# A change to a kernel

A Trainium2 kernel in Tile for eight cores. Each change is traced through the code before it is run; then its result is given, and at the end why.

## The inputs

From the reference program:

~~~python
kernel_name = 'mk_conv_preact_d2_conv_nchw256_f8a961'
~~~

The reference program's inputs, by name, type and shape, before any split over the cores:

~~~text
x: bfloat16 [4, 256, 64, 64]
L0_conv_Wq: bfloat16 [256, 256]
L0_conv_Wk: bfloat16 [256, 256, 2, 2]
L0_conv_Wv: bfloat16 [256, 256, 2, 2]
L0_conv_rel_h: bfloat16 [1, 8, 32, 1, 32]
L0_conv_rel_w: bfloat16 [1, 8, 32, 32, 1]
L1_conv_w_qkv: bfloat16 [768, 256]
L1_conv_b_qkv: bfloat16 [768]
L1_conv_w_pe: bfloat16 [256, 1, 7, 7]
L1_conv_b_pe: bfloat16 [256]
L1_conv_w_proj: bfloat16 [256, 256]
L1_conv_b_proj: bfloat16 [256]
~~~

## The kernel

This version passes the check below.

~~~python
from collections import deque
import concourse.masks as masks
from concourse import bass, mybir
BF = mybir.dt.bfloat16
F32 = mybir.dt.float32
I32 = mybir.dt.int32
ACT = mybir.ActivationFunctionType
ALU = mybir.AluOpType
AX = mybir.AxisListType
RG = [list(range(8))]
SCALE = 32 ** -0.5
GN_EPS = 1e-5
VW = 34
PADW = 70
VROWS = 23
def input_shard_spec():
    return {
        "x": ("core_a", None, ("core_b", "hbm"), None),
        "L0_conv_rel_w": (None, None, None, ("core_b", "hbm"), None),
    }
class Unit:
    def __init__(self, layer, b):
        self.layer, self.b = layer, b
        self.K = self.q = self.V = None
class Kernel:
    def __init__(self, tc, ins, outs, sb, pp):
        self.tc, self.nc, self.ins, self.outs = tc, tc.nc, ins, outs
        self.sb, self.pp = sb, pp
        self.out_step = 0
        self.chains = []
        self.seq = 0
        self.step = 0
        self.used = {"bg": -9, "cv": -9}
        self.conv_open = False
        self.cols = 0.0
    def t(self, shape, dtype, name, bufs=1, tag=None):
        return self.sb.tile(shape, dtype, name=name, tag=tag or name, bufs=bufs)
    def bank_for(self):
        names = ["bg"] if self.conv_open else ["bg", "cv"]
        name = min(names, key=lambda n: self.used[n])
        return name if self.used[name] <= self.step - 2 else None
    def bg(self, shape=(128, 512), dtype=F32):
        names = ["bg"] if self.conv_open else ["bg", "cv"]
        name = min(names, key=lambda n: self.used[n])
        self.used[name] = self.step
        return self.bgp.tile(list(shape), dtype, name=name, tag=name)
    def mark(self):
        for name in ("bg", "cv"):
            if self.used[name] >= self.step - 3:
                self.used[name] = self.step
    def mm(self, out, lhsT, rhs, start, stop, rows=128):
        n = 1
        for d in rhs.shape[1:]:
            n *= d
        self.cols += n * rows / 128
        self.nc.tensor.matmul(out, lhsT=lhsT, rhs=rhs, start=start, stop=stop)
    def tr(self, out, src):
        self.cols += 128
        self.nc.tensor.transpose(out, src, self.ident[:])
    def setup(self):
        nc, ins = self.nc, self.ins
        pid = nc.partition_id()
        self.quad0 = (pid // 4) * 4
        why = "the core index is below 8"
        def slot(v, lo, hi):
            return nc.s_assert_within(v, lo, hi, skip_runtime_bounds_check_because=why)
        self.turn_slot = [None]
        for p in range(1, 4):
            x = pid - self.quad0 + p
            self.turn_slot.append(slot(self.quad0 + x - (x // 4) * 4, 0, 7))
        top = pid * ((pid + 3) // 4 - pid // 4)
        self.top_slot = slot(top, 0, 7)
        bot = (pid + 2) + (9 - (pid + 2)) * ((pid + 1) // 4 - pid // 4)
        self.bot_slot = slot(bot, 2, 9)
        self.xs = [self.t([128, 2, 1024], BF, f"xs{b}") for b in range(2)]
        raw = self.t([128, 2 * 4 * 1400], BF, "big")
        wk = raw[:, 0:2048].rearrange("p (o c) -> p o c", o=2)
        wv = raw[:, 2048:4096].rearrange("p (o c) -> p o c", o=2)
        wq = raw[:, 4096:4608].rearrange("p (o c) -> p o c", o=2)
        wp = raw[:, 4608:5120].rearrange("p (o c) -> p o c", o=2)
        wqkv = raw[:, 5120:6656].rearrange("p (o c) -> p o c", o=6)
        self.raw = (wqkv, wp)
        self.xload(0, 0)
        self.xload(0, 1)
        nc.sync.dma_start(out=wq, in_=ins["L0_conv_Wq"].rearrange("(o p) c -> p o c", p=128))
        nc.sync.dma_start(out=wk, in_=ins["L0_conv_Wk"].rearrange("(o p) c a b -> p o (c a b)", p=128))
        nc.sync.dma_start(out=wv, in_=ins["L0_conv_Wv"].rearrange("(o p) c a b -> p o (c a b)", p=128))
        self.relh = self.t([128, 2, 32], BF, "relh")
        self.relw = self.t([128, 2, 8], BF, "relw")
        nc.sync.dma_start(
            out=self.relh[:],
            in_=ins["L0_conv_rel_h"].rearrange("z h d i j -> (z h d i) j").rearrange("(o p) j -> p o j", p=128),
        )
        nc.sync.dma_start(
            out=self.relw[:],
            in_=ins["L0_conv_rel_w"].rearrange("z h d i j -> (z h d) (i j)").rearrange("(o p) i -> p o i", p=128),
        )
        tiny = self.t([128, 2], F32, "tiny")
        nc.vector.memset(tiny[:], 1.0)
        nc.scalar.activation(tiny[:, 0:1], tiny[:, 1:2], ACT.Sqrt)
        self.tiny = tiny
        self.ident = self.t([128, 128], BF, "ident")
        masks.make_identity(nc, self.ident[:])
        self.G = self.t([128, 128], F32, "G")
        nc.gpsimd.memset(self.G[:], 1.0 / 32.0)
        g3 = self.G[:].rearrange("p (b c) -> p b c", b=16)
        nc.gpsimd.affine_select(out=g3, in_=g3, compare_op=ALU.is_ge, fill=0.0, base=0, pattern=[[-8, 16], [0, 8]], channel_multiplier=1)
        nc.gpsimd.affine_select(out=g3, in_=g3, compare_op=ALU.is_ge, fill=0.0, base=7, pattern=[[8, 16], [0, 8]], channel_multiplier=-1)
        self.WkT = [self.t([128, 4, 256], BF, f"WkT{c}") for c in range(2)]
        self.WvT = [self.t([128, 4, 256], BF, f"WvT{c}") for c in range(2)]
        self.WqT = self.t([128, 2, 256], BF, "WqT")
        self.WpT = self.t([128, 2, 256], BF, "WpT")
        self.WqkvT = self.t([128, 2, 3, 256], BF, "WqkvT")
        sv = self.gn_stats(self.xs[0])
        ev = self.gn_gather(sv)
        for cc in range(2):
            for o in range(2):
                if cc + o == 0:
                    ps = self.hp.tile([128, 512], BF, name="h", tag="h")
                self.tr(ps[:, cc * 256 + o * 128 : cc * 256 + o * 128 + 128], wq[:, o, cc * 128 : cc * 128 + 128])
        nc.scalar.copy(self.WqT[:].rearrange("p c o -> p (c o)"), ps[:])
        self.conv_w(self.WkT, wk, [nc.scalar.copy] * 4)
        self.wv = wv
        return ev
    def conv_w(self, dst, src, copies):
        for i in range(4):
            cc, t0 = i // 2, i % 2 * 2
            ps = self.hp.tile([128, 512], BF, name="h", tag="h")
            for tap in (t0, t0 + 1):
                for o in range(2):
                    c0 = (tap - t0) * 256 + o * 128
                    self.tr(ps[:, c0 : c0 + 128], src[:, o, :].rearrange("p (c t) -> p c t", t=4)[:, cc * 128 : cc * 128 + 128, tap])
            copies[i](dst[cc][:, t0 : t0 + 2, :].rearrange("p t o -> p (t o)"), ps[:])
    def setup_late(self, gate):
        nc, ins = self.nc, self.ins
        wqkv, wp = self.raw
        gt = self.t([128, 4], F32, "gate")
        nc.sync.dma_start(out=gt[:], in_=gate)
        self.xload(1, 0)
        self.xload(1, 1)
        nc.sync.dma_start(out=wqkv, in_=ins["L1_conv_w_qkv"].rearrange("(o p) c -> p o c", p=128))
        nc.sync.dma_start(out=wp, in_=ins["L1_conv_w_proj"].rearrange("(o p) c -> p o c", p=128))
        self.bqkv16 = self.t([128, 3, 2], BF, "bqkv16")
        self.bmisc16 = self.t([128, 2, 2], BF, "bmisc16")
        self.wst = self.t([128, 8, 2, 7], BF, "wst")
        nc.gpsimd.memset(self.wst[:], 0.0)
    def load_small(self):
        nc, ins = self.nc, self.ins
        for h in range(8):
            nc.sync.dma_start(
                out=self.bqkv16[32 * (h % 4) : 32 * (h % 4) + 32, :, h // 4],
                in_=ins["L1_conv_b_qkv"][96 * h : 96 * h + 96].rearrange("(t d) -> d t", t=3),
            )
        nc.sync.dma_start(out=self.bmisc16[:, 0, :], in_=ins["L1_conv_b_pe"].rearrange("(o p) -> p o", p=128))
        nc.sync.dma_start(out=self.bmisc16[:, 1, :], in_=ins["L1_conv_b_proj"].rearrange("(o p) -> p o", p=128))
        wpe = ins["L1_conv_w_pe"].rearrange("(j c) z y x -> c (j z) y x", c=32)
        for s in range(4):
            for g in range(2):
                if 4 * g + s < 7:
                    nc.sync.dma_start(out=self.wst[s : s + 125 : 4, :, g, :], in_=wpe[:, :, 4 * g + s, :])
    def xload(self, b, c):
        self.nc.sync.dma_start(
            out=self.xs[b][:, c, :],
            in_=self.ins["x"][b, c * 128 : (c + 1) * 128].rearrange("p h w -> p (h w)"),
        )
    def setup_l1(self):
        nc = self.nc
        wqkv, wp = self.raw
        def qkvw(cc):
            def f():
                bank = self.bg((128, 1024), BF)
                for o in range(6):
                    self.tr(bank[:, o * 128 : o * 128 + 128], wqkv[:, o, cc * 128 : cc * 128 + 128])
                nc.vector.tensor_copy(
                    self.WqkvT[:, cc].rearrange("p t (h d) -> p t h d", d=32),
                    bank[:, 0:768].rearrange("p (h t d) -> p t h d", t=3, d=32),
                )
            return f
        def projw():
            bank = self.bg((128, 1024), BF)
            for cc in range(2):
                for o in range(2):
                    self.tr(bank[:, cc * 256 + o * 128 : cc * 256 + o * 128 + 128], wp[:, o, cc * 128 : cc * 128 + 128])
            nc.vector.tensor_copy(self.WpT[:].rearrange("p c o -> p (c o)"), bank[:, 0:512])
        def biases():
            self.bqkv = self.t([128, 3, 2], F32, "bqkv")
            nc.vector.tensor_copy(self.bqkv[:], self.bqkv16[:])
            self.bmisc = self.t([128, 2, 2], F32, "bmisc")
            nc.vector.tensor_copy(self.bmisc[:], self.bmisc16[:])
            self.bcat = self.t([128, 2], F32, "bcat")
            nc.vector.tensor_add(self.bcat[:], self.bqkv[:, 2, :], self.bmisc[:, 0, :])
            self.m32 = self.t([128, 32], BF, "m32")
            with nc.allow_low_precision(reason="sum of one 1 and three 0"):
                nc.vector.tensor_reduce(self.m32[:], self.ident[:].rearrange("p (c s) -> p c s", s=4), axis=AX.X, op=ALU.add)
            self.Wc = self.t([128, 2, 14, 4, 32], BF, "Wc")
        def wc(o, j):
            return lambda: nc.vector.tensor_tensor(
                self.Wc[:, o, :, j, :],
                self.m32[:].unsqueeze(1).to_broadcast([128, 14, 32]),
                self.wst[:, o * 4 + j].rearrange("p g x -> p (g x)").unsqueeze(2).to_broadcast([128, 14, 32]),
                op=ALU.mult,
            )
        items = [(10, None, self.load_small), (400, "b", qkvw(0)), (400, "b", qkvw(1)), (300, "b", projw), (10, None, biases)]
        for o in range(2):
            for j in range(4):
                items += [(10, None, wc(o, j)), 1]
        self.chain(3, items, 12)
    def allgather(self, dst, src):
        with self.tc.collective(replica_groups=RG, shared_outs=[dst], sems=1) as cc:
            (recv,) = cc.sems
            cc.remote_dma_broadcast_einops(dst, src, remote_sem=recv, repeat="R p f -> S p R f")
            cc.wait_inc(recv, 16, acquire=[dst])
    def gn_stats(self, src, st=None):
        nc = self.nc
        sv = self.t([128, 2, 2], F32, "gsv", 2)
        m2 = self.t([128, 2], F32, "gm2", 2)
        given = st is not None
        if not given:
            st = self.t([128, 2, 2, 6], F32, "gst", 2)
        for c in range(2):
            if not given:
                for h in range(2):
                    nc.vector.bn_stats(out=st[:, c, h, :], in_=src[:, c, h * 512 : (h + 1) * 512])
        for c in range(2):
            nc.vector.bn_aggr(out=sv[:, c, :], in_=st[:, c])
        nc.vector.tensor_mul(m2[:], sv[:, :, 0], sv[:, :, 0])
        nc.vector.tensor_add(sv[:, :, 1], sv[:, :, 1], m2[:])
        return sv
    def gn_gather(self, sv):
        ev = self.t([128, 8, 4], F32, "gev", 2)
        self.allgather(ev[:], sv[:].rearrange("p c s -> p (c s)"))
        return ev
    def gn_scale(self, ev, act=False):
        nc = self.nc
        red = self.t([128, 4], F32, "gred", 2)
        nc.vector.tensor_reduce(
            red[:], ev[:, bass.ds(self.quad0, 4), :].rearrange("p r f -> p f r"), axis=AX.X, op=ALU.add
        )
        ps = self.hp.tile([128, 512], F32, name="h", tag="h") if act else self.bg()
        nc.tensor.matmul(ps[:, 0:4], lhsT=self.G[:], rhs=red[:], start=True, stop=True)
        if act:
            self.conv_w(self.WvT, self.wv, [lambda d, s: self.late.append((d, s))] * 4)
        gs = self.t([128, 2, 2], F32, "ggs", 2)
        nc.vector.tensor_copy(gs[:].rearrange("p c s -> p (c s)"), ps[:, 0:4])
        mean, e2 = gs[:, :, 0], gs[:, :, 1]
        v = self.t([128, 2], F32, "gv", 2)
        y = self.t([128, 2], F32, "gy", 2)
        a = self.t([128, 2], F32, "ga", 2)
        nb = self.t([128, 2], F32, "gnb", 2)
        nc.vector.tensor_mul(a[:], mean, mean)
        nc.vector.scalar_tensor_tensor(v[:], e2, GN_EPS, a[:], op0=ALU.add, op1=ALU.subtract)
        if act:
            nc.scalar.activation(a[:], v[:], ACT.Sqrt)
            nc.vector.reciprocal(y[:], a[:])
        else:
            ii = self.t([128, 2], I32, "gii", 2)
            nc.vector.tensor_single_scalar(ii[:], v[:].bitcast(I32), 1, op=ALU.arith_shift_right)
            nc.vector.tensor_scalar(y[:].bitcast(I32), ii[:], -1.0, 1597463007.0, ALU.mult, ALU.add)
            for _ in range(3):
                nc.vector.tensor_mul(a[:], y[:], y[:])
                nc.vector.scalar_tensor_tensor(a[:], a[:], -0.5, v[:], op0=ALU.mult, op1=ALU.mult)
                nc.vector.scalar_tensor_tensor(y[:], a[:], 1.5, y[:], op0=ALU.add, op1=ALU.mult)
        nc.vector.scalar_tensor_tensor(nb[:], mean, -1.0, y[:], op0=ALU.mult, op1=ALU.mult)
        return red, y, nb
    def gn_apply(self, src, scale, nb):
        xn = self.t([128, 2, 1024], BF, "xn")
        for c in range(2):
            self.nc.vector.tensor_scalar(xn[:, c, :], src[:, c, :], scale[:, c : c + 1], nb[:, c : c + 1], ALU.mult, ALU.add)
        return xn
    def gn_apply_taps(self, src, scale, nb, act=False):
        nc = self.nc
        xt = [self.t([128, 4, 256], BF, f"xt{c}", 2) for c in range(2)]
        for c in range(2):
            v = src[:, c, :].rearrange("p (i a j b) -> p a i j b", i=8, a=2, j=32, b=2)
            for a in range(2):
                dst = xt[c][:, 2 * a : 2 * a + 2, :].rearrange("p b (i j) -> p i j b", i=8)
                if act and (c, a) == (1, 1):
                    nc.scalar.activation(dst, v[:, a], ACT.Identity, bias=nb[:, c : c + 1], scale=scale[:, c : c + 1])
                else:
                    nc.vector.tensor_scalar(dst, v[:, a], scale[:, c : c + 1], nb[:, c : c + 1], ALU.mult, ALU.add)
        return xt
    def l0_k(self, xt, u, o, ps, part=None):
        for cc in (0, 1) if part is None else (part,):
            for tap in range(4):
                self.mm(
                    ps, self.WkT[cc][:, tap, o * 128 : o * 128 + 128], xt[cc][:, tap, :], (cc, tap) == (0, 0), (cc, tap) == (1, 3)
                )
        if part != 0:
            self.nc.vector.tensor_tensor(u.kq[o][:], ps, self.pos[o][:].rearrange("p i j -> p (i j)"), op=ALU.add)
    def l0_send(self, u, what, o):
        src = (u.kq, u.vq)[what][o]
        ev = self.t([128, 8, 256], BF, "lev", 4)
        u.ev[what, o] = ev
        self.allgather(ev[:], src[:] if what == 0 else src[:].rearrange("p k f -> p (k f)"))
    def l0_take(self, u, what, o):
        ev = u.ev[what, o]
        for p in range(1, 4):
            src = ev[:, bass.ds(self.turn_slot[p], 1), :]
            if what == 0:
                self.nc.vector.tensor_copy(u.K[o][:, p * 256 : p * 256 + 256], src.rearrange("p s k -> p (s k)"))
            else:
                self.nc.vector.tensor_copy(
                    u.V[o][:, 2 * p : 2 * p + 2, :, 0:32], src.rearrange("p s (k h d) -> p (s k) h d", k=2, h=4)
                )
    def l0_v(self, xt, u, o, ps, part=None):
        for k in (0, 1) if part is None else (part,):
            n = 0
            for cc in range(2):
                for tap in range(4):
                    self.mm(
                        ps[:, k, :], xt[cc][:, tap, k * 128 : k * 128 + 128], self.WvT[cc][:, tap, o * 128 : o * 128 + 128],
                        n == 0, n == 7,
                    )
                    n += 1
        if part != 0:
            self.nc.vector.tensor_copy(u.vq[o][:], ps)
            self.nc.vector.tensor_copy(u.V[o][:, 0:2, :, 0:32], u.vq[o][:].rearrange("p k (h d) -> p k h d", h=4))
    def new_v(self, u):
        u.V = [self.t([128, 8, 4, VW], BF, f"V{o}", 2) for o in range(2)]
        for o in range(2):
            self.nc.gpsimd.memset(u.V[o][:, :, :, 32:VW], 1.0)
    def l0_q(self, xt, u, o, a, ps, act=False):
        for cc in range(2):
            self.mm(
                ps,
                self.WqT[:, cc, o * 128 : o * 128 + 128],
                xt[cc][:, 2 * a : 2 * a + 2, :].rearrange("p b k -> p (b k)"),
                cc == 0,
                cc == 1,
            )
        dst = u.q[o][:].rearrange("p (i a j b) -> p a b i j", i=8, a=2, j=32, b=2)[:, a]
        src = ps.rearrange("p (b i j) -> p b i j", b=2, i=8)
        if act:
            self.nc.scalar.copy(dst, src)
        else:
            self.nc.vector.tensor_copy(dst, src)
    def new_qk(self, u):
        u.q = [self.t([128, 1024], BF, f"q{o}", 2) for o in range(2)]
        u.K = [self.t([128, 1024], BF, f"K{o}", 2) for o in range(2)]
    def new_l0(self, u):
        u.kq = [self.t([128, 256], BF, f"kq{o}", 2) for o in range(2)]
        u.vq = [self.t([128, 2, 128], BF, f"vq{o}", 2) for o in range(2)]
        u.ev = {}
        u.ready = 0
        self.new_qk(u)
        self.new_v(u)
    def l0_items(self, u, box, o):
        bank = {}
        def k(part):
            def f():
                if part == 0:
                    bank["k"] = self.bg()[:, 0:256]
                self.l0_k(box["xt"], u, o, bank["k"], part)
                self.mark()
                if part:
                    self.l0_send(u, 0, o)
            return f
        def v(part):
            def f():
                if part == 0:
                    bank["v"] = self.bg((128, 2, 128))[:]
                self.l0_v(box["xt"], u, o, bank["v"], part)
                self.mark()
                if part:
                    self.l0_send(u, 1, o)
            return f
        def q(a):
            return lambda: self.l0_q(box["xt"], u, o, a, self.bg()[:])
        def take():
            self.l0_take(u, 0, o)
            self.l0_take(u, 1, o)
            u.ready += 1
        work = [(530, "b", k(0)), (530, None, k(1)), (530, "b", v(0)), (530, None, v(1)), (530, "b", q(0)), (530, "b", q(1))]
        return work + [5, (10, None, take)]
    def proj_rows(self, out, WT, col0, xn, half, bias):
        ps = self.bg()[:]
        for cc in range(2):
            self.mm(ps, WT(cc)[:, col0 : col0 + 128], xn[:, cc, half * 512 : half * 512 + 512], cc == 0, cc == 1)
        src = ps if len(out.shape) == 2 else ps.rearrange("p (r w) -> p r w", w=out.shape[-1])
        self.nc.vector.tensor_scalar(out, src, bias, None, ALU.add)
    def chain(self, prio, items, delay=0):
        self.chains.append([prio, self.seq, self.step + delay, deque(items)])
        self.seq += 1
    def allowed(self, item):
        kind = item[1]
        if kind == "b" and self.bank_for() is None:
            return False
        if kind == "c" and self.used["cv"] > self.step - 2:
            return False
        return len(item) < 4 or item[3]()
    def run_bg(self, budget):
        while True:
            pick = None
            for ch in sorted(self.chains, key=lambda c: (c[0], c[1])):
                while ch[3] and isinstance(ch[3][0], int) and ch[2] <= self.step:
                    ch[2] = self.step + ch[3].popleft()
                if ch[3] and ch[2] <= self.step and self.allowed(ch[3][0]):
                    pick = ch
                    break
            self.chains = [c for c in self.chains if c[3]]
            if pick is None or budget - pick[3][0][0] < -400:
                return budget
            item = pick[3].popleft()
            item[2]()
            budget -= item[0]
        return budget
    def drain_bg(self, pred):
        while pred() and self.chains:
            self.step += 1
            self.run_bg(600)
    def prep_l0(self, u):
        box = {}
        def stats():
            box["ev"] = self.gn_gather(self.gn_stats(self.xs[u.b]))
        def norm():
            _, scale, nb = self.gn_scale(box["ev"])
            box["xt"] = self.gn_apply_taps(self.xs[u.b], scale, nb)
            self.new_l0(u)
        self.chain(1, [(10, None, stats), 6, (60, "b", norm), 6] + self.l0_items(u, box, 0) + self.l0_items(u, box, 1), 9)
    def prep_l1(self, u, x1, st):
        nc = self.nc
        u.x1 = x1
        u.done = 0
        box = {}
        u.cat = self.t([128, 2, 1024], BF, "cat", 2)
        u.have = {}
        u.ready = 0
        u.conv_left = 4
        u.halo_step = 10**6
        def stats():
            box["ev"] = self.gn_gather(self.gn_stats(x1, st))
        def norm():
            _, scale, nb = self.gn_scale(box["ev"])
            box["xn"] = self.gn_apply(x1, scale, nb)
            self.new_qk(u)
            self.new_v(u)
            u.vp = self.t([128, 2, VROWS * PADW], BF, "vpad", 2)
            nc.gpsimd.memset(u.vp[:], 0.0)
        def vt(o, half):
            def f():
                dst = u.vp[:, o, :].rearrange("p (r w) -> p r w", w=PADW)[:, 3 + 8 * half : 11 + 8 * half, 3:67]
                self.proj_rows(dst, lambda cc: self.WqkvT[:, cc, 2], o * 128, box["xn"], half, self.bqkv[:, 2, o : o + 1])
            return f
        def qk(t, o, half):
            def f():
                self.proj_rows(
                    (u.q, u.K)[t][o][:, half * 512 : half * 512 + 512],
                    lambda cc: self.WqkvT[:, cc, t],
                    o * 128,
                    box["xn"],
                    half,
                    self.bqkv[:, t, o : o + 1],
                )
                u.ready += 1
            return f
        def v(pair):
            def f():
                ps = self.bg((128, 2, 256))
                for k in range(2):
                    n0 = (2 * pair + k) * 128
                    for cc in range(2):
                        self.mm(ps[:, k, :], box["xn"][:, cc, n0 : n0 + 128], self.WqkvT[:, cc, 2], cc == 0, cc == 1)
                for o in range(2):
                    nc.vector.tensor_copy(
                        u.V[o][:, 2 * pair : 2 * pair + 2, :, 0:32],
                        ps[:, :, o * 128 : o * 128 + 128].rearrange("p k (h d) -> p k h d", d=32),
                    )
                u.ready += 1
            return f
        vr = lambda o: u.vp[:, o, :].rearrange("p (r w) -> p r w", w=PADW)
        def halo_send():
            send = self.t([128, 2, 2, 192], BF, "hsend")
            for o in range(2):
                nc.vector.tensor_copy(send[:, 0, o, :].rearrange("p (r w) -> p r w", w=64), vr(o)[:, 3:6, 3:67])
                nc.vector.tensor_copy(send[:, 1, o, :].rearrange("p (r w) -> p r w", w=64), vr(o)[:, 16:19, 3:67])
            box["hev"] = ev = self.t([128, 10, 768], BF, "hev")
            nc.gpsimd.memset(ev[:, 0, :], 0.0)
            nc.gpsimd.memset(ev[:, 9, :], 0.0)
            self.allgather(ev[:, 1:9, :], send[:].rearrange("p e o f -> p (e o f)"))
            u.halo_step = self.step + 7
        def halo_take():
            ev = box["hev"]
            for o in range(2):
                for e, slot, r0 in ((1, self.top_slot, 0), (0, self.bot_slot, 19)):
                    off = (e * 2 + o) * 192
                    nc.vector.tensor_copy(
                        vr(o)[:, r0 : r0 + 3, 3:67],
                        ev[:, bass.ds(slot, 1), off : off + 192].rearrange("p s (r w) -> p (s r) w", w=64),
                    )
        def stack(o):
            def f():
                if o == 0:
                    u.S = self.t([128, 2, 4, 20 * PADW], BF, "big")
                for j in range(4):
                    nc.sync.dma_start(out=u.S[:, o, j, :], in_=self.windows(u.vp[32 * j : 32 * j + 32, o, :]))
            return f
        def conv(o, half):
            bank = {}
            def part(k0, k1):
                def f():
                    if k0 == 0:
                        self.conv_open = True
                        bank["t"] = self.bgp.tile([128, 512], F32, name="cv", tag="cv")
                    ps = bank["t"]
                    for k in range(k0, k1):
                        g, dx = divmod(k, 7)
                        for j in range(4):
                            src = u.S[:, o, j, :].rearrange("p (r w) -> p r w", w=PADW)
                            self.mm(
                                ps[32 * j : 32 * j + 32, :].rearrange("p (r w) -> p r w", w=64),
                                self.Wc[:, o, k, j, :],
                                src[:, 8 * half + 4 * g : 8 * half + 4 * g + 8, dx : dx + 64],
                                k == 0,
                                k == 13,
                            )
                    if k1 == 14:
                        self.used["cv"] = self.step
                        self.conv_open = False
                        u.conv_left -= 1
                        for qb in (2 * half, 2 * half + 1):
                            self.add_cat(u, o, qb, ps[:, (qb % 2) * 256 : (qb % 2) * 256 + 256], self.bcat[:, o : o + 1])
                return f
            return [(640, "c" if k == 0 else None, part(k, k + 2)) for k in range(0, 14, 2)]
        items = [(10, None, stats), 5, (60, "b", norm), 5]
        for o in range(2):
            for half in range(2):
                items.append((530, "b", vt(o, half)))
        items += [2, (10, None, halo_send)]
        for t, o, half in ((1, 0, 0), (0, 0, 0), (1, 0, 1), (0, 0, 1), (1, 1, 0), (1, 1, 1), (0, 1, 0), (0, 1, 1)):
            items.append((530, "b", qk(t, o, half)))
        for pair in range(4):
            items.append((530, "b", v(pair)))
        self.chain(1, items, 1)
        prev = u.prev
        items = [(10, None, halo_take, lambda: self.step >= u.halo_step), 1]
        items += [(10, None, stack(0), lambda: prev is None or prev.conv_left == 0), (10, None, stack(1)), 9]
        items += [i for half in range(2) for o in range(2) for i in conv(o, half)]
        self.chain(4, items, 1)
    def windows(self, src):
        ap = [list(d) for d in src.ap]
        return bass.AP(tensor=src.tensor, offset=src.offset, ap=[ap[0], [PADW, 4], [1, 20 * PADW]])
    def add_cat(self, u, o, qb, src, bias):
        nc = self.nc
        dst = u.cat[:, o, qb * 256 : qb * 256 + 256]
        if (o, qb) not in u.have:
            u.have[o, qb] = 1
            if bias is None:
                nc.vector.tensor_copy(dst, src)
            else:
                nc.vector.tensor_scalar(dst, src, bias, None, ALU.add)
            return
        u.have[o, qb] = 2
        if bias is None:
            nc.vector.tensor_add(dst, src, dst)
        else:
            nc.vector.scalar_tensor_tensor(dst, src, bias, dst, op0=ALU.add, op1=ALU.add)
        if all(u.have.get((c, qb)) == 2 for c in range(2)):
            box = {}
            self.chain(
                2,
                [(530, "b", lambda: self.out_piece(u, qb, box), lambda: self.step >= self.out_step), 6, (10, None, lambda: self.store(u, qb, box))],
                1,
            )
    def out_piece(self, u, qb, box):
        nc = self.nc
        self.out_step = self.step + 7
        ps = self.bg((128, 2, 256))
        ob = self.t([128, 2, 256], BF, "ob", 3)
        for oo in range(2):
            for cc in range(2):
                self.mm(
                    ps[:, oo, :], self.WpT[:, cc, oo * 128 : oo * 128 + 128], u.cat[:, cc, qb * 256 : qb * 256 + 256],
                    cc == 0, cc == 1,
                )
        for oo in range(2):
            nc.vector.scalar_tensor_tensor(
                ob[:, oo, :], ps[:, oo, :], self.bmisc[:, 1, oo : oo + 1], u.x1[:, oo, qb * 256 : qb * 256 + 256],
                op0=ALU.add, op1=ALU.add,
            )
        box["og"] = self.t([128, 8, 512], BF, "og", 2)
        self.allgather(box["og"][:], ob[:].rearrange("p o n -> p (o n)"))
    def store(self, u, qb, box):
        og = box["og"]
        for g in range(2):
            for oo in range(2):
                dst = self.outs[0][2 * g + u.b, oo * 128 : oo * 128 + 128].rearrange("p (i r) w -> p i r w", i=4)
                self.nc.sync.dma_start(
                    out=dst[:, :, 4 * qb : 4 * qb + 4, :].rearrange("p i r w -> p i (r w)"),
                    in_=og[:, 4 * g : 4 * g + 4, oo * 256 : oo * 256 + 256],
                )
    def job_done(self, u, qb, o, acc):
        nc = self.nc
        a4 = acc[:, 0 : 8 * 33].rearrange("p (n f) -> p n f", f=33)
        rec = self.t([128, 8], F32, "rec", 4)
        at = self.t([128, 2, 128], BF, "at", 4)
        nc.vector.reciprocal(rec[:].unsqueeze(2), a4[:, :, 32:33])
        nc.vector.tensor_tensor(
            at[:].rearrange("p q (h d) -> p (q h) d", d=32),
            a4[:, :, 0:32],
            rec[:].unsqueeze(2).to_broadcast([128, 8, 32]),
            op=ALU.mult,
        )
        def turn():
            ps = self.bg((128, 1024), BF)
            for qc in range(2):
                self.tr(ps[:, qc * 128 : qc * 128 + 128], at[:, qc, :])
            if u.layer == 0:
                x1 = u.x1[:, o, qb * 256 : qb * 256 + 256]
                nc.vector.tensor_tensor(x1, ps[:, 0:256], self.xs[u.b][:, o, qb * 256 : qb * 256 + 256], op=ALU.add)
                nc.vector.bn_stats(out=u.st[:, o, qb, :], in_=x1)
            else:
                self.add_cat(u, o, qb, ps[:, 0:256], None)
            u.done += 1
            if u.done == 8 and u.layer == 0:
                self.prep_l1(u.next, u.x1, u.st)
        self.chain(0, [(150, "b", turn)], 2)
    def qk(self, tiles, sc):
        for kk in range(2):
            for n, (j, u, qb, o, kp, h) in enumerate(tiles):
                if u.layer == 0 and kp == 0:
                    key = u.kq[o][32 * h : 32 * h + 32, kk * 128 : kk * 128 + 128]
                else:
                    k0 = (2 * kp + kk) * 128
                    key = u.K[o][32 * h : 32 * h + 32, k0 : k0 + 128]
                self.mm(sc[:, n, kk * 256 : kk * 256 + 256], key, u.q[o][32 * h : 32 * h + 32, qb * 256 : qb * 256 + 256], True, True, rows=32)
    def av(self, tile, p, n):
        j, u, qb, o, kp, h = tile
        if (kp, h) == (0, 0):
            self.acc = self.accp.tile([128, 512], F32, name="acc")
        for kk in range(2):
            for qc in range(2):
                c0 = (qc * 4 + h) * 33
                self.mm(
                    self.acc[:, c0 : c0 + 33],
                    p[:, n, kk * 256 + qc * 128 : kk * 256 + qc * 128 + 128],
                    u.V[o][:, 2 * kp + kk, h, 0:33],
                    (kp, h, kk, qc) == (0, 0, 0, 0),
                    (kp, h, kk, qc) == (3, 3, 1, 1),
                )
        if (kp, h) == (3, 3):
            self.job_done(u, qb, o, self.acc)
            self.acc = None
            return True
        return False
    def head(self, A0):
        nc = self.nc
        self.late = []
        self.pos = [self.t([128, 8, 32], BF, f"pos{o}") for o in range(2)]
        ev = self.setup()
        self.new_l0(A0)
        for o in range(2):
            nc.gpsimd.tensor_tensor(
                self.pos[o][:],
                self.relh[:, o, :].unsqueeze(1).to_broadcast([128, 8, 32]),
                self.relw[:, o, :].unsqueeze(2).to_broadcast([128, 8, 32]),
                op=ALU.add,
            )
        red, scale, nb = self.gn_scale(ev, act=True)
        nc.scalar.activation(self.tiny[:, 0:1], self.tiny[:, 1:2], ACT.Exp)
        xt = self.gn_apply_taps(self.xs[0], scale, nb, act=True)
        for d, s in self.late:
            nc.scalar.copy(d, s)
        self.setup_late(red[:])
        h = lambda: self.hp.tile([128, 512], F32, name="h", tag="h")[:]
        self.l0_k(xt, A0, 0, h()[:, 0:256])
        self.l0_send(A0, 0, 0)
        self.l0_q(xt, A0, 0, 0, h())
        self.l0_q(xt, A0, 0, 1, h(), act=True)
        return xt
    def run(self):
        units = [Unit(0, 0), Unit(0, 1), Unit(1, 0), Unit(1, 1)]
        A0, B0, A1, B1 = units
        A0.next, B0.next = A1, B1
        A1.prev, B1.prev = None, A1
        for u in (A0, B0):
            u.x1 = self.t([128, 2, 1024], BF, f"x1_{u.b}")
            u.st = self.t([128, 2, 4, 6], F32, f"st_{u.b}")
            u.done = 0
        with self.tc.psum_pool(name="hp", bufs=8) as hp:
            self.hp = hp
            xt = self.head(A0)
        with (
            self.tc.psum_pool(name="scp", bufs=1) as self.sc,
            self.tc.psum_pool(name="accp", bufs=1) as self.accp,
            self.tc.psum_pool(name="bgp", bufs=1) as self.bgp,
        ):
            self.attention(units, xt)
    def attention(self, units, xt):
        nc = self.nc
        A0, B0, A1, B1 = units
        jobs = [(u, qb, o) for u in (A0, B0) for o in range(2) for qb in range(4)]
        jobs += [(u, qb, o) for u in (A1, B1) for qb in range(4) for o in range(2)]
        order = [(j, 0) for j in (0, 1)] + [(j, kp) for j in (0, 1) for kp in (1, 2, 3)]
        order += [(j, kp) for j in range(2, len(jobs)) for kp in range(4)]
        tiles = [(j,) + jobs[j] + (kp, h) for j, kp in order for h in range(4)]
        steps, i = [], 0
        while i < len(tiles):
            w = 3 if len(steps) % 2 == 0 else 2
            steps.append(tiles[i : i + w])
            i += w
        def need(j, u, o):
            if u.layer:
                return 12
            return 0 if (u is A0 and o == 0) else o + 1
        pend = []
        cur = 0
        closed = -9
        credit = 0.0
        deficit = 0.0
        take_k, take_v = 2, 7
        self.acc = None
        def weighted(limit):
            nonlocal cur, closed
            n = 0
            if self.step < closed + 2:
                return
            while pend and n < limit:
                pend.sort(key=lambda e: e[0][0])
                tl, pt, k, s0 = pend[0]
                if tl[0] != cur or s0 > self.step - 2:
                    return
                if tl[1] is A0 and tl[4] > 0 and self.step < take_v:
                    return
                pend.pop(0)
                n += 1
                if self.av(tl, pt, k):
                    cur += 1
                    closed = self.step
                    return
        A0.ready = 1
        for s, tl in enumerate(steps):
            self.step = s
            for e in tl:
                if e[1].ready < need(e[0], e[1], e[3]):
                    print("forced", s, e[1].layer, e[1].b, e[3], e[1].ready)
                    self.drain_bg(lambda: e[1].ready < need(e[0], e[1], e[3]))
            self.step = s
            w = len(tl)
            self.cols = 0.0
            if s % 2 == 0:
                sc = self.sc.tile([128, 3, 512], F32, name="scA", tag="scA")
                p = self.pp.tile([128, 3, 512], BF, name="pA", tag="pA")
            else:
                sc = self.sc.tile([128, 2, 512], F32, name="scB", tag="scB")
                p = self.pp.tile([128, 2, 512], BF, name="pB", tag="pB")
            self.qk(tl, sc)
            nc.scalar.activation(p[:, 0:w, :], sc[:, 0:w, :], ACT.Exp, scale=SCALE)
            for n, e in enumerate(tl):
                pend.append((e, p, n, s))
            if s == 1:
                self.l0_v(xt, A0, 0, self.bg((128, 2, 128))[:])
                self.l0_send(A0, 1, 0)
                self.chain(0, self.l0_items(A0, {"xt": xt}, 1), 4)
                self.prep_l0(B0)
                self.setup_l1()
            if s == take_k:
                self.l0_take(A0, 0, 0)
            if s == take_v:
                self.l0_take(A0, 1, 0)
            weighted(8)
            before = 51 + 426.7 * len(steps[max(s - 1, 0)])
            credit = min(credit + before - 370 - 68 * len(steps[max(s - 2, 0)]), 800)
            credit = self.run_bg(credit)
            deficit = max(-800, min(2000, deficit + 1.1 * before - self.cols))
            while deficit > 100 and credit > -400 and self.acc is not None:
                n = int(min(248, deficit))
                nc.tensor.matmul(
                    self.acc[:, 264 : 264 + n], lhsT=self.WqT[:, 0, 0:128], rhs=self.WkT[0][:, 0, 0:n], start=False, stop=False,
                    skip_group_check=True,
                )
                credit -= n * 0.513
                deficit -= n
        while pend:
            self.step += 2
            weighted(99)
        self.drain_bg(lambda: True)
def kernel(tc, ins, outs):
    with (
        tc.sbuf_pool(name="sb", bufs=1) as sb,
        tc.sbuf_pool(name="pp", bufs=6) as pp,
        tc.manual_schedule(),
    ):
        Kernel(tc, ins, outs, sb, pp).run()
~~~

## The check

Each version is built for the chip and then run in the instruction-level simulator with its race detector on. The run must end, and the outputs must be finite and agree with the reference within bounds. A version can fail by a data race, a semaphore race, a deadlock, NaN or inf, wrong values, a read of memory that it has not written, or a refusal by the build. The simulator fills memory that was never written with NaN and refuses most reads of bytes that still belong to an earlier tile. Tile gives a tile its slot at its first write; tiles of one tag take their slots in the order in which the code first writes them, while other ready work may be reordered; a deadlock over slots is found when the kernel is built. The race detector takes semaphore waits and drains, with what follows from them, as order. Queue order serves between TensorE's matmuls and transposes, except in the row-tile case below; on another engine it does not order a compute instruction's write after an earlier compute instruction's read, whatever the distance. It also counts as data races, when nothing orders them, two engines on one PSUM bank and 32-partition quadrant, reads included; two matmuls from different row tiles of one tiling mode into one bank and quadrant; and two Pool instructions in which different Q7 cores both read or both write the same 16 partitions, the cores being counted from each operand's start partition. A wait on an engine's compute instruction covers its earlier compute instructions. Most reads of SBUF or PSUM bytes last written under another tensor's name are refused, padding included.

## Change 1, to the kernel above

~~~diff
--- before.py
+++ after.py
@@ -194,7 +194,7 @@
                 nc.vector.tensor_reduce(self.m32[:], self.ident[:].rearrange("p (c s) -> p c s", s=4), axis=AX.X, op=ALU.add)
             self.Wc = self.t([128, 2, 14, 4, 32], BF, "Wc")
         def wc(o, j):
-            return lambda: nc.vector.tensor_tensor(
+            return lambda: nc.gpsimd.tensor_tensor(
                 self.Wc[:, o, :, j, :],
                 self.m32[:].unsqueeze(1).to_broadcast([128, 14, 32]),
                 self.wst[:, o * 4 + j].rearrange("p g x -> p (g x)").unsqueeze(2).to_broadcast([128, 14, 32]),
@@ -230,12 +230,14 @@
         ev = self.t([128, 8, 4], F32, "gev", 2)
         self.allgather(ev[:], sv[:].rearrange("p c s -> p (c s)"))
         return ev
-    def gn_scale(self, ev, act=False):
-        nc = self.nc
+    def gn_sum(self, ev):
         red = self.t([128, 4], F32, "gred", 2)
-        nc.vector.tensor_reduce(
+        self.nc.vector.tensor_reduce(
             red[:], ev[:, bass.ds(self.quad0, 4), :].rearrange("p r f -> p f r"), axis=AX.X, op=ALU.add
         )
+        return red
+    def gn_scale(self, red, act=False):
+        nc = self.nc
         ps = self.hp.tile([128, 512], F32, name="h", tag="h") if act else self.bg()
         nc.tensor.matmul(ps[:, 0:4], lhsT=self.G[:], rhs=red[:], start=True, stop=True)
         if act:
@@ -247,21 +249,31 @@
         y = self.t([128, 2], F32, "gy", 2)
         a = self.t([128, 2], F32, "ga", 2)
         nb = self.t([128, 2], F32, "gnb", 2)
-        nc.vector.tensor_mul(a[:], mean, mean)
-        nc.vector.scalar_tensor_tensor(v[:], e2, GN_EPS, a[:], op0=ALU.add, op1=ALU.subtract)
         if act:
+            eng = nc.vector
+            eng.tensor_mul(a[:], mean, mean)
+            eng.scalar_tensor_tensor(v[:], e2, GN_EPS, a[:], op0=ALU.add, op1=ALU.subtract)
             nc.scalar.activation(a[:], v[:], ACT.Sqrt)
-            nc.vector.reciprocal(y[:], a[:])
+            eng.reciprocal(y[:], a[:])
+            eng.scalar_tensor_tensor(nb[:], mean, -1.0, y[:], op0=ALU.mult, op1=ALU.mult)
         else:
+            eng = nc.gpsimd
+            hv = self.t([128, 2], F32, "ghv", 2)
             ii = self.t([128, 2], I32, "gii", 2)
-            nc.vector.tensor_single_scalar(ii[:], v[:].bitcast(I32), 1, op=ALU.arith_shift_right)
-            nc.vector.tensor_scalar(y[:].bitcast(I32), ii[:], -1.0, 1597463007.0, ALU.mult, ALU.add)
+            eng.tensor_mul(a[:], mean, mean)
+            eng.tensor_scalar(v[:], e2, GN_EPS, None, ALU.add)
+            eng.tensor_sub(v[:], v[:], a[:])
+            eng.tensor_single_scalar(ii[:], v[:].bitcast(I32), 1, op=ALU.arith_shift_right)
+            eng.tensor_scalar(y[:].bitcast(I32), ii[:], -1.0, 1597463007.0, ALU.mult, ALU.add)
+            eng.tensor_scalar(hv[:], v[:], -0.5, None, ALU.mult)
             for _ in range(3):
-                nc.vector.tensor_mul(a[:], y[:], y[:])
-                nc.vector.scalar_tensor_tensor(a[:], a[:], -0.5, v[:], op0=ALU.mult, op1=ALU.mult)
-                nc.vector.scalar_tensor_tensor(y[:], a[:], 1.5, y[:], op0=ALU.add, op1=ALU.mult)
-        nc.vector.scalar_tensor_tensor(nb[:], mean, -1.0, y[:], op0=ALU.mult, op1=ALU.mult)
-        return red, y, nb
+                eng.tensor_mul(a[:], y[:], y[:])
+                eng.tensor_mul(a[:], a[:], hv[:])
+                eng.tensor_scalar(a[:], a[:], 1.5, None, ALU.add)
+                eng.tensor_mul(y[:], a[:], y[:])
+            eng.tensor_mul(nb[:], mean, y[:])
+            eng.tensor_scalar(nb[:], nb[:], -1.0, None, ALU.mult)
+        return y, nb
     def gn_apply(self, src, scale, nb):
         xn = self.t([128, 2, 1024], BF, "xn")
         for c in range(2):
@@ -412,11 +424,14 @@
         box = {}
         def stats():
             box["ev"] = self.gn_gather(self.gn_stats(self.xs[u.b]))
+        def total():
+            box["red"] = self.gn_sum(box["ev"])
+        def scales():
+            box["sc"] = self.gn_scale(box["red"])
         def norm():
-            _, scale, nb = self.gn_scale(box["ev"])
-            box["xt"] = self.gn_apply_taps(self.xs[u.b], scale, nb)
+            box["xt"] = self.gn_apply_taps(self.xs[u.b], *box["sc"])
             self.new_l0(u)
-        self.chain(1, [(10, None, stats), 6, (60, "b", norm), 6] + self.l0_items(u, box, 0) + self.l0_items(u, box, 1), 9)
+        self.chain(1, [(10, None, stats), 5, (10, None, total), 2, (60, "b", scales), 5, (10, None, norm), 3] + self.l0_items(u, box, 0) + self.l0_items(u, box, 1), 9)
     def prep_l1(self, u, x1, st):
         nc = self.nc
         u.x1 = x1
@@ -429,9 +444,12 @@
         u.halo_step = 10**6
         def stats():
             box["ev"] = self.gn_gather(self.gn_stats(x1, st))
+        def total():
+            box["red"] = self.gn_sum(box["ev"])
+        def scales():
+            box["sc"] = self.gn_scale(box["red"])
         def norm():
-            _, scale, nb = self.gn_scale(box["ev"])
-            box["xn"] = self.gn_apply(x1, scale, nb)
+            box["xn"] = self.gn_apply(x1, *box["sc"])
             self.new_qk(u)
             self.new_v(u)
             u.vp = self.t([128, 2, VROWS * PADW], BF, "vpad", 2)
@@ -521,7 +539,7 @@
                             self.add_cat(u, o, qb, ps[:, (qb % 2) * 256 : (qb % 2) * 256 + 256], self.bcat[:, o : o + 1])
                 return f
             return [(640, "c" if k == 0 else None, part(k, k + 2)) for k in range(0, 14, 2)]
-        items = [(10, None, stats), 5, (60, "b", norm), 5]
+        items = [(10, None, stats), 4, (10, None, total), 2, (60, "b", scales), 5, (10, None, norm), 2]
         for o in range(2):
             for half in range(2):
                 items.append((530, "b", vt(o, half)))
@@ -655,7 +673,8 @@
                 self.relw[:, o, :].unsqueeze(2).to_broadcast([128, 8, 32]),
                 op=ALU.add,
             )
-        red, scale, nb = self.gn_scale(ev, act=True)
+        red = self.gn_sum(ev)
+        scale, nb = self.gn_scale(red, act=True)
         nc.scalar.activation(self.tiny[:, 0:1], self.tiny[:, 1:2], ACT.Exp)
         xt = self.gn_apply_taps(self.xs[0], scale, nb, act=True)
         for d, s in self.late:
~~~

### Trace

1. The hunks, in order.
 - `wc`: the eight multiplies into `self.Wc[:, o, :, j, :]` move from `nc.vector` to `nc.gpsimd`. Operands are `m32`, `wst` and `Wc`.
 - `gn_scale` is split. The new `gn_sum` writes `gred`; `gn_scale` now takes `red`.
 - Statistics arithmetic: the `act` branch keeps its vector and scalar instructions. The other branch moves to `nc.gpsimd`, splits each `scalar_tensor_tensor` and adds the tile `ghv` [128, 2] F32, bufs 2. The return value becomes `y, nb`.
 - `prep_l0`: `total`, `scales` and `norm` become three items, with waits 5, 2, 5, 3.
 - `prep_l1`: the same split, with waits 4, 2, 5, 2.
 - `head`: calls `gn_sum`, then `gn_scale(red, act=True)`.

2. `wc` operands. The output is 14 rows of 32 bf16 with row step 4*32 = 128 elements. The inputs are `m32` repeated over 14 and 14 `wst` values repeated over 32. `m32`, `wst` and `Wc` all come from `self.t`, hence from `self.sb`, so GpSimd touches no PSUM. Every operand starts at partition 0 and spans 128, so Q7 core k serves partitions 16k to 16k+15 of each. Different cores do not meet on one group of 16, which closes the core-crossing form of race.

3. `wc` order. `m32` is written by `nc.vector.tensor_reduce` in `biases`, an earlier item of the same chain. `wst` is first written by `nc.gpsimd.memset(self.wst[:], 0.0)` in `setup_late` and then by the DMAs of `load_small`, also before. These are tile accesses, so Tile places the semaphores. For o=0, j=0 the call writes `Wc[:, 0, :, 0, :]`; the middle call o=1, j=0 and the last o=1, j=3 write disjoint slices. Together the eight cover `Wc`. Could a convolution matmul be issued before them? The chain is ready at step 13 and takes 1 step between the `wc` items. `conv` belongs to A1, whose `prep_l1` waits for `u.done == 8`. A0 has 8 jobs of 16 tiles, 128 tiles at 2.5 a step, so about step 51. The writes come first in program order.

4. `gn_sum` and its callers. It reads `ev[:, bass.ds(self.quad0, 4), :]`, all written by the gather, and fills `red` [128, 4]. The matmul `rhs=red[:]` then reads F32 as before. All three callers of `gn_scale` pass a red: `head` passes `red`, and both chains pass `box["red"]`. `setup_late(red[:])` still receives the same tile. Both unpackings use two values, and `*box["sc"]` fills `scale, nb`. No stale three-value unpacking remains.

5. Legality of the moved statistics. Does GpSimd read PSUM here? `mean, e2 = gs[:, :, 0], gs[:, :, 1]`, and `gs` is an SBUF tile filled by `nc.vector.tensor_copy(..., ps[:, 0:4])`. The PSUM read remains on VectorE. `v`, `a`, `y`, `nb`, `hv` and `ii` are all `self.t` tiles, so none is in PSUM. The scalars are immediates.

6. Is each form accepted on the new engine? `tensor_mul`, `tensor_sub` and `tensor_scalar` on F32 are plain elementwise work, which the Trainium skill's GPSIMD page says that engine can run, more slowly. The `scalar_tensor_tensor` forms are gone from this branch. The form left in doubt is `eng.tensor_single_scalar(ii[:], v[:].bitcast(I32), 1, op=ALU.arith_shift_right)`. It has int32 in and int32 out, 4-byte aligned. The Trainium skill does not say whether a 32-bit shift is allowed on GpSimd, so this stays an open risk of refusal and not a finding.

7. Values. With v = var + eps, the seed is i = 1597463007 - (bits >> 1), as before. An fp32 path rounds the integers, and three Newton trips absorb that. One trip is a = y*y, a = a*hv with hv = -0.5*v, a = a + 1.5, y = a*y. That equals y*(1.5 - 0.5*v*y*y), the removed formula with another association. After the first, second and third trip the relative error falls from about 3e-2 to 2e-3, 5e-6, and then fp32 noise. `nb` is mean*y, then negated: the same value. The split `v = e2 + eps`, then `v - a`, keeps the old order.

8. Dependencies inside the Pool sequence. Most instructions read what their predecessor wrote, and `a` and `y` are rewritten in each of the three trips. Program order does not hold Q7 cores together, but every operand is [128, 2] from partition 0, so each core reads only what it wrote itself. Write-after-read on this engine needs a semaphore under the check; all are tile accesses and Tile tracks RAW, WAR and WAW. `hv` is written by `eng.tensor_scalar(hv[:], v[:], -0.5, None, ALU.mult)` before the loop's first read. In-place operands such as `tensor_mul(a[:], a[:], hv[:])` coincide element for element.

9. Slots and lifetimes. `scale` and `nb` now live about 5 steps longer, to `norm`. The tags `gy` and `gnb` have 2 slots, used in the order head, B0, A1, B1. A1 reuses head's slots, whose readers were issued in `head`. B1 reuses B0's, read by B0's `norm` around step 25 to 30, before B0's jobs. `gred` follows the same order: its readers are the matmul, plus the gate DMA for head. `ghv` and `gii` have only three users. No tile needs a slot whose reader is issued later.

10. PSUM. `scales` keeps kind `"b"`, so `bank_for` guards its bank. `norm` no longer takes a bank, and `None` is right because `gn_apply` and `gn_apply_taps` read only SBUF. The copy out of `ps` is issued in the same item as the matmul.

11. Schedule. The `prep_l1` waits before the first `vt` rise from 10 to 13 steps. Can lateness trap `drain_bg`? A1's preparation starts near step 55 and its tiles start near 102. If one is forced, the loop advances `self.step` and runs chains until `ready` is 12; the producers are in the chain itself. `halo_step` is set by `halo_send` and the `stack` gate is unchanged, so no circular wait appears.

12. Space, padded to 32 bytes per partition. `xs` 8192, `big` 22400, relh/relw/tiny/ident/G 960, `WkT`+`WvT` 8192, `WqT`+`WpT`+`WqkvT` 5120, `wst` 224, `Wc` 7168, `xn` 4096, `xt` 8192, `kq`+`vq` 4096, `lev` 16384, `V` 8704, `q`+`K` 16384, `vpad` 12928, `cat` 8192, `hsend` 1536, `hev` 15360, `ob` 3072, `og` 16384, `at` 2048, `x1` 8192, `pos` 1024, the `p` tiles 30720, gate/bias/m32 tiles 256, old statistics with `rec` and `st` 1536. The total is 211360. `ghv` adds 64, giving 211424 against about 212,800: about 1,400 bytes spare.

13. Weighing. No race, unwritten read, slot cycle or wrong formula was found. The riskiest new access is the Pool chain reading `gs` and rewriting `a` and `y`; it is closed by `gs` being an SBUF copy and by operands that all start at partition 0 under Tile's dependencies. The remaining doubt is a build refusal of the int32 shift on GpSimd, which no printed line decides. The forecast is that the version passes.

Verdict before the run: it passes the check (chance of passing: 69 in 100).

### Result

The version was refused by the build.

~~~text
AssertionError: tensor_scalar on nc.gpsimd: op0=arith_shift_right and op1=bypass must each be one of bypass, add, subtract, mult, max, min, is_equal, is_gt, is_ge, is_le, is_lt, the Pool engine's TENSOR_SCALAR op set (neuron-cc: NCC_IXCG966 "Instruction engine check failed (Pool)"; a bit-vector op pair is a Vector-engine-only form there, NCC_IBIR766). not_equal and the bit-vector ops run on nc.vector.tensor_scalar; divide, pow, mod and abs_max on neither engine's tensor_scalar
~~~

## Trying a fix

Step 6 left this open: `eng.tensor_single_scalar(ii[:], v[:].bitcast(I32), 1, op=ALU.arith_shift_right)` became a Pool instruction through `eng = nc.gpsimd`. The message names its pair, op0=arith_shift_right and op1=bypass, and the shift is outside Pool's TENSOR_SCALAR set. VectorE must run this line.

~~~diff
--- before.py
+++ after.py
@@ -264,5 +264,5 @@
             eng.tensor_scalar(v[:], e2, GN_EPS, None, ALU.add)
             eng.tensor_sub(v[:], v[:], a[:])
-            eng.tensor_single_scalar(ii[:], v[:].bitcast(I32), 1, op=ALU.arith_shift_right)
+            nc.vector.tensor_single_scalar(ii[:], v[:].bitcast(I32), 1, op=ALU.arith_shift_right)
             eng.tensor_scalar(y[:].bitcast(I32), ii[:], -1.0, 1597463007.0, ALU.mult, ALU.add)
             eng.tensor_scalar(hv[:], v[:], -0.5, None, ALU.mult)
~~~

The shift returns to the engine that ran it before the change. The other Pool `tensor_scalar` calls use only add, mult and bypass, all in the printed set. The new crossings, `v` to VectorE and `ii` back to Pool, are tile accesses that Tile orders, and they follow program order. No tile is added, so 211424 of about 212,800 bytes stands. The main remaining risk is a fault later in the build or run that the refusal hid. Chance of passing: 83 in 100.

The patched version passed the check.

The run confirms that the shift's engine was the refused point and that no second fault lay behind it in the check; the patched version was not run on a chip. The patch cures the fault and gives up one Pool instruction, with a crossing to VectorE and back. "VectorE must run this line" holds for the shift as written; mult is in Pool's set, so a multiply by 0.5 might stand in for it on Pool.

## Why change 1 failed

The rule comes from the message: on Pool, both ops of a `tensor_scalar` have to belong to that engine's own op set, whatever the dtype or memory of the operands. `tensor_single_scalar` is built as such a call with its second op left at bypass, so the rule reaches it too. Before the change, `nc.vector` in front of the call protected it.

On a chip. The build refuses this version, so no program exists and nothing reaches a chip.

The trace in hindsight. Step 6 reached the right line, quoted the shift, and then left it as "an open risk of refusal and not a finding". Step 5 had already called the scalars immediates and the operands SBUF tiles, so legality was judged mostly by memory and dtype; the op of each `tensor_scalar` was not tested against its engine. Step 13 then forecast a pass over that one open doubt. The printed code showed that this was the only op in the new Pool branch other than add, subtract or multiply, which made it the one to weigh. The list that decides it appears in the message.

Step 12's total holds. Its last entry of 1536 bytes is the padded sum of the old statistics tiles (1024, with `gii`), `rec` (128) and the two `st` tiles (384), and a spare of about 1,400 bytes follows. The patched version passed with both `ghv` and `gii` in place.

To carry over. When a `tensor_scalar` or `tensor_single_scalar` moves from VectorE to GpSimd, check each ALU op against Pool's set; an arithmetic shift is refused there even on int32 SBUF operands.
